# A change to a kernel

A Trainium2 kernel in raw Bass. Each change is traced through the code before it is run; then its result is given, and at the end why.

## The inputs

From the reference program:

~~~python
kernel_name = 'mk_adaln_attn_ffn_d1_seqx_r4_589c89'
~~~

The reference program's inputs, by name, type and shape:

~~~text
x: float32 [8, 512, 256]
fside_16xSxS_0: float32 [16, 512, 512]
cond_64: float32 [8, 64]
mask_BxS_bk0: bool [8, 512]
L0_cond_g_in: float32 [256]
L0_cond_null_attn_bias: float32 [16]
L0_cond_Wq: float32 [256, 1024]
L0_cond_Wkv: float32 [256, 128]
L0_cond_Wo: float32 [1024, 256]
L0_cond_g_out: float32 [256]
L0_attn_Wq: float32 [256, 256]
L0_attn_bq: float32 [256]
L0_attn_Wdown: float32 [256, 64]
L0_attn_bdown: float32 [64]
L0_attn_Wup: float32 [64, 512]
L0_attn_bup: float32 [512]
L0_attn_Wout: float32 [256, 256]
L0_attn_bout: float32 [256]
L0_cond2_wt: float32 [8, 256]
L0_cond2_wg: float32 [8, 64]
L0_cond2_w_gate: float32 [8, 256, 128]
L0_cond2_w_up: float32 [8, 256, 128]
L0_cond2_w_down: float32 [8, 128, 256]
L0_cond2_sw_gate: float32 [256, 256]
L0_cond2_sw_up: float32 [256, 256]
L0_cond2_sw_down: float32 [256, 256]
L0_ffn_in_proj_w: float32 [768, 256]
L0_ffn_in_proj_b: float32 [768]
L0_ffn_out_proj_w: float32 [256, 256]
L0_ffn_out_proj_b: float32 [256]
L0_ffn_ln1_g: float32 [256]
L0_ffn_ln1_b: float32 [256]
L0_ffn_ln2_g: float32 [256]
L0_ffn_ln2_b: float32 [256]
L0_ffn_w_group: float32 [256, 4]
L0_ffn_b_group: float32 [4]
L0_ffn_w_expert: float32 [4, 256, 2]
L0_ffn_b_expert: float32 [4, 2]
L0_ffn_w1: float32 [8, 256, 512]
L0_ffn_b1: float32 [8, 512]
L0_ffn_w2: float32 [8, 512, 256]
L0_ffn_b2: float32 [8, 256]
~~~

## The kernel

This version passes the check below. Parts that the changes do not touch are left out, as marked.

~~~python
from contextlib import ExitStack
import numpy as np
import concourse.bass as bass
from concourse import mybir
F32 = mybir.dt.float32
F32R = mybir.dt.float32r
I32 = mybir.dt.int32
U8 = mybir.dt.uint8
BF16 = mybir.dt.bfloat16
ALU = mybir.AluOpType
ACT = mybir.ActivationFunctionType
AX = mybir.AxisListType.X
P = 128
NB = 8
S = 512
NT = 4
D = 256
H = 16
DH = 64
NN = NB * NT
EPS = 1e-5
NEG = -1.0e30
CAUSAL = [0, 128, 384, 768, 1280]
VN = DH + H
HB = 32
LOTS = ([(0, 0), (0, 1), (1, 1)], [(kt, 2) for kt in range(3)], [(kt, 3) for kt in range(4)])
E8, M = 8, 128
NS_E = 2 * NN + E8
CAP = NN * P
F = 512
NS_H = NN + E8 - 1
ROW = D + 2
class Dry:
    def op(self, *a, **k):
        return self
# ... lines 36 to 38 left out
    def value_load(self, *a, **k):
        return 0
class Counts:
    def __init__(self, nc, ctx):
        self.nc, self.ctx = nc, ctx
        self.sem, self.value, self.real = {}, {}, False
        self.idle, self.over, self.count, self.landed = {True: [], False: []}, set(), {}, []
        self.born, self.part = {}, 0
    def begin(self, name):
        idle = self.idle[name[:2] == "i_"]
        self.sem[name] = idle.pop(0) if idle else self._new()
        self.value[name] = {}
        self.born[name] = self.part
    def _new(self):
        i = len(self.count)
        self.count[i] = 0
        return (i, self.ctx.enter_context(self.nc.semaphore(f"s{i}")))
    def did(self, name, *key):
        step = 16 if name[:2] in ("d_", "i_") else 1
        if not self.real:
            if name not in self.sem:
                self.begin(name)
            assert name not in self.over, name
            i = self.sem[name][0]
            self.count[i] += step
            assert key not in self.value[name], (name, key)
            self.value[name][key] = self.count[i]
        return self.sem[name][1], step
    def mark(self):
        self.landed.append([(name, *list(v)[-1]) for name, v in self.value.items() if name[:2] in ("d_", "i_")])
    def retire(self, last, kept=()):
        for name in list(self.sem):
            if name not in self.over and self.born[name] <= last and not name.startswith(kept):
                self.over.add(name)
                self.idle[name[:2] == "i_"].append(self.sem[name])
class Waits:
    def __init__(self, e, counts):
        self.e, self.c, self.seen = e, counts, {}
    def wait_ge(self, *conds):
        if not self.c.real:
            return
        want = {}
        flat = list(conds)
        while flat:
            x = flat.pop(0)
            if isinstance(x, list):
                flat = x + flat
            elif x is not None:
                i, sem = self.c.sem[x[0]]
                v = self.c.value[x[0]][x[1:]]
                if v > max(self.seen.get(i, 0), want.get(i, (0, 0))[0]):
                    want[i] = (v, sem)
        for i, (v, sem) in want.items():
            self.e.wait_ge(sem, v)
            self.seen[i] = v
class Cell:
    def __init__(self, ap, *over):
        self.ap, self.over = ap, list(over)
class Use:
    def __init__(self, i, cell):
        self.i, self.ap, self.room = i, cell.ap, cell.over
class Ring:
    def __init__(self, cells):
        self.cells = [c if isinstance(c, Cell) else Cell(c) for c in cells]
        self.n, self.taken = 0, {}
    def take(self, key, *over):
        if key not in self.taken:
            i = self.n % len(self.cells)
            self.n += 1
            self.taken[key] = Use(i, self.cells[i])
            self.cells[i].over = list(over)
        return self.taken[key]
    def of(self, key):
        return self.taken[key] if key in self.taken else Use(0, self.cells[0])
class Arena:
    def __init__(self, nc, start, end):
        self.nc, self.start, self.pos, self.end = nc, start, start, end
    def __call__(self, name, shape, dt=F32):
        size = int(np.prod(shape[1:])) * mybir.dt.size(dt)
        at = (self.pos + 31) // 32 * 32
        self.pos = at + size
        assert self.pos <= self.end, (name, self.pos, self.end)
        return self.nc.alloc_sbuf_tensor_at(name, list(shape), dt, offset=at)
class Spaces:
    def __init__(self, *arenas):
        self.arenas = arenas
    def __call__(self, name, shape, dt=F32):
        size = int(np.prod(shape[1:])) * mybir.dt.size(dt)
        for a in self.arenas:
            if (a.pos + 31) // 32 * 32 + size <= a.end:
                return a(name, shape, dt)
        raise AssertionError((name, size, [a.end - a.pos for a in self.arenas]))
def at(name, *key):
    return (name, *key)
def merge(*streams):
    done, out = [0] * len(streams), []
    total = max(n for _, n in streams)
    for k in range(1, total + 1):
        for i, (g, n) in enumerate(streams):
            while done[i] < n * k // total:
                done[i] += 1
                out += next(g, [])
    for g, _ in streams:
        for x in g:
            out += x
    return out
def weave(*streams):
    done = [0] * len(streams)
    total = max(n for _, n in streams)
    for k in range(1, total + 1):
        out = []
        for i, (g, n) in enumerate(streams):
            while done[i] < n * k // total:
                done[i] += 1
                out += next(g, [])
        yield out
    rest = [x for g, _ in streams for part in g for x in part]
    if rest:
        yield rest
def cols(t):
    return t[tuple(slice(None) for _ in t.shape)]
def heads(ap, d=16):
    return ap.rearrange("p (h d) -> p h d", d=d)
SEG = [0, 130, 386, 772]
TURNED = [384 * t for t in range(NT)]
ALL = [(0, 129), (129, 386), (386, 771), (771, 1284)]
def nulls(rows):
    return rows.rearrange("p j (a b) -> p j a b", a=2)[:, :, :, 128:130]
def turned(ap, kt):
    if kt == NT - 1:
        return ap[:, TURNED[kt] + kt * P:TURNED[kt] + NT * P]
    return ap[:, 0:NT * 384].rearrange("p (t c) -> p t c", c=384)[:, kt:NT, kt * P:(kt + 1) * P]
def of_pair(ap, p):
    return ap[:, :, 2 * p:2 * p + 2].rearrange("p (a b) j -> p j a b", a=2)
def pre_steps(b):
    yield [("ln_x", b)]
    yield [("norm_x", b)]
    yield [("turn_x", b, 0)]
    yield [("turn_x", b, 1)]
    yield [("keys", b)]
    yield [("vals", b)]
def head_front(b, t):
    yield [("q2", b, t)]
    yield [("kv2", b, t)]
def head_middle(b, t):
    for u in range(4):
        yield [("hs", b, t, u)]
    yield [("hs_soft", b, t)]
    yield [("hs_sum", b, t)]
    for u in range(4):
        yield [("hv", b, t, u)]
    yield [("hv_end", b, t)]
def head_back(b, t):
    yield [("turn_o", b, t)]
    yield []
    yield [("x1", b, t)]
def head_steps(b):
    yield [("turn_h", b, 0)]
    yield [("turn_h", b, 1)]
    yield [("lat", b)]
    for i in range(NT + 3):
        parts = []
        if i >= 3:
            parts.append((head_back(b, i - 3), 3))
        if i < NT:
            parts.append((head_front(b, i), 2))
        if 1 <= i <= NT:
            parts.append((head_middle(b, i - 1), 11))
        yield from weave(*parts)
def last_heads():
    b = NB - 1
    start = [[("turn_h", b, 0)], [("turn_h", b, 1)], [("lat", b)]]
    start += [x for t in range(2) for x in head_front(b, t)]
    one = list(weave((head_middle(b, 0), 11), (head_middle(b, 1), 11), (head_front(b, 2), 2))) + list(head_front(b, 3))
    two = list(weave((head_middle(b, 2), 11), (head_middle(b, 3), 11), (head_back(b, 0), 3), (head_back(b, 1), 3)))
    return start, one, two, list(weave((head_back(b, 2), 3), (head_back(b, 3), 3)))
CLEARS = 32
FOLD_AT = 4
HROWS = 6
def order_one():
    out = [("ln_x", 0), ("norm_x", 0), ("fold_key",), ("turn_x", 0, 0), ("turn_x", 0, 1), ("keys", 0), ("vals", 0),
           ("queries", 0, 0), ("rest",)]
    half = H // 2
    last = NB * half
    def step(m):
        new, old, done = m < last, 1 <= m <= last, 2 <= m <= last + 1
        n, o, d = [(x // half, x % half) for x in (m, m - 1, m - 2)]
        score = lambda t: [("score", *n, t)] if new else []
        soft = lambda t: [("soft", *n, t)] if new else []
        turn = lambda *lots: [("turn_p", o[0], 2 * o[1] + j, lot) for j, lot in lots] if old else []
        x = [("values", *d)] if done else []
        yield x + ([("causal", m)] if m < half else []) + score(0) + ([("divide", *d)] if done else [])
        yield turn((0, 0), (0, 1)) + ([("nulls", *n)] if new else []) + soft(0)
        yield ([("normal", *o)] if old else []) + ([("queries", (m + 1) // half, (m + 1) % half)] if m + 1 < last else [])
        yield score(1)
        yield turn((0, 2), (1, 0)) + soft(1) + ([("spread", *o)] if old else [])
        x = [("project", *d)] if done else []
        end = done and d[1] == half - 1
        yield x + ([("pn_turn", d[0])] if end else [])
        yield score(2)
        yield turn((1, 1), (1, 2)) + soft(2) + ([("null", d[0], 0)] if end else [])
        yield [("null", d[0], 1), ("norm_o", d[0], 0)] if end else []
        yield score(3) + ([("norm_o", d[0], 1)] if end else [])
        yield [("turn_r", *o)] if old else []
        yield soft(3)
    side, hd = [], None
    for m in range(last + 2):
        if m >= half and m - half < CLEARS:
            out.append(("clear", m - half))
        if m == FOLD_AT:
            out.append(("fold_value",))
        if m % half == 1 and m // half + 1 < NB:
            side.append([pre_steps(m // half + 1), 0.18, 0.0])
        if m >= half + 2 and (m - 2) % half == 0:
            if hd:
                out += [y for part in hd[0] for y in part]
            hd = [head_steps((m - 2) // half - 1), 0.6, 0.0]
            side.append(hd)
        for x in step(m):
            out += x
            for s in side:
                s[2] += s[1]
                while s[2] >= 1.0:
                    s[2] -= 1.0
                    out += next(s[0], [])
    out += [y for part in hd[0] for y in part]
    return out, [y for stage in last_heads() for part in stage for y in part]
def setup_one(k, nc, ins):
    k.split = (k.hi - 160000) // 32 * 32
    sb, top = Arena(nc, k.base, k.split), Arena(nc, k.split, k.hi)
    k.order1, k.tail1 = order_one()
    k.xin = sb("xin", [P, NT, D])
    k.gin = top("w_gin", [P, 2])
    k.wq = top("w_wq", [P, 2, 1024])
    k.wk = sb("w_wk", [P, 2, 2, DH])
    k.wvn = sb("w_wvn", [P, 2, VN])
    k.nk = sb("w_nk", [P, DH])
    k.nb = sb("w_nb", [P, NT, H])
    k.nv = sb("w_nv", [P, 1])
    k.mrow = Ring([sb(f"mrow{i}", [P, S], U8) for i in range(2)])
    k.mneg = Ring([sb(f"mneg{i}", [P, S], BF16) for i in range(2)])
    k.mone1 = sb("mone1", [P, P], BF16)
    k.bias = top("bias", [P, H, 1280])
    k.wo = top("w_wo", [P, 8, D])
    k.gout = top("w_gout", [P, 2])
    k.awq = sb("w_awq", [P, 2, D])
    k.bq = sb("w_bq", [P, D])
    k.wd = sb("w_wd", [P, 2, DH])
    k.bd = sb("w_bd", [DH, 1])
    k.wup = sb("w_wup", [DH + 1, 512])
    k.wout = sb("w_wout", [P, 2, D])
    k.bout = sb("w_bout", [P, D])
    k.tmpA = sb("prod", [P, 3072])
    k.nvwo = sb("nvwo", [2 * HB, D])
    k.xnT = Ring([top(f"xnT{i}", [P, 2, S]) for i in range(2)])
    k.qT = Ring([top(f"qT{i}", [P, S]) for i in range(2)])
    k.oTT = Ring([top(f"oTT{i}", [P, S]) for i in range(2)])
    k.kz = Ring([top(f"kz{i}", [P, S]) for i in range(2)])
    k.vt = Ring([top(f"vt{i}", [P, NT, DH]) for i in range(2)])
    k.snl = Ring([sb(f"snl{i}", [P, NT, H]) for i in range(2)])
    k.pb = Ring([top(f"pb{i}", [P, 2, 1284]) for i in range(2)])
    k.ptb = Ring([top(f"ptb{i}", [P, 1664]) for i in range(2)])
    k.mst = Ring([sb(f"mst{i}", [P, 2, 2, NT]) for i in range(4)])
    k.rcb = Ring([sb(f"rcb{i}", [P, H, NT]) for i in range(2)])
    k.rcw = Ring([top("rcw", [P, NT, P])])
    k.rsb = Ring([top("rsb", [P, S])])
    k.pnn = Ring([sb(f"pnn{i}", [P, 2, 2, HB]) for i in range(2)])
    k.pnT = sb("pnT", [2 * HB, 2 * P])
    k.hn = sb("hn", [P, NT, D])
    k.hT = sb("hT", [P, 2, S])
    k.latT = sb("latT", [DH + 1, S])
    k.qs = Ring([sb(f"qs{i}", [P, D]) for i in range(3)])
    k.kvs = Ring([sb(f"kvs{i}", [P, 2, D]) for i in range(3)])
    k.sc = Ring([sb(f"sc{i}", [P, D]) for i in range(2)])
    k.sm = Ring([sb(f"sm{i}", [P, 3, H]) for i in range(2)])
    obs = [sb(f"ob{i}", [P, D]) for i in range(2)]
    k.obs = obs
    k.ob = Ring(obs)
    k.ob.cells[0].over = [at("nvwo_mm", 0)]
    k.zt = top("zt", [P, D])
    k.oT = Ring([sb(f"oT{i}", [P, 2, P]) for i in range(2)])
    k.xr = Ring([sb(f"xr{i}", [P, D]) for i in range(2)])
    k.prod = Ring([k.tmpA[:, i * 1024:(i + 1) * 1024] for i in range(3)])
    for cell in k.prod.cells:
        cell.over = [at("wn1", 0), at("wn1", 1)]
    for step, *key in k.order1 + k.tail1:
        if step in ("hs", "hv"):
            k.prod.take((step, *key), at(step + "_r", *key))
    k.lnx = ln_tiles(sb, "lnx", 1)
    k.early_exp = top("early_exp", [P, NT])
    k.nmr, k.minus = sb("nmr", [P, NT]), sb("minus", [P, NT])
    k.lno = ln_tiles(sb, "lno", 2)
    k.nvb = obs[0][:, :].rearrange("p (c h) -> p c h", c=8)
    k.rS = Ring([k.ps[:, i, :] for i in (0, 1, 2, 3)])
    k.rM = Ring([k.ps[:, i, :] for i in (4, 7)])
    k.acc = [k.ps[:, i, :] for i in (5, 6)]
def ln_tiles(sb, tag, n):
    return [dict(st=sb(f"{tag}st{i}", [P, NT, 6]), mv=sb(f"{tag}mv{i}", [P, NT, 2]),
                 ve=sb(f"{tag}ve{i}", [P, NT]), rs=sb(f"{tag}rs{i}", [P, NT])) for i in range(n)]
def sync_one(k, sp, w):
    ins, did = k.ins, k.c.did
    xv = ins["x"].rearrange("b (t p) d -> b p t d", p=P)
    wkv = ins["cond_wkv"].rearrange("(c p) n -> p c n", p=P)
    def once(name, dst, src):
        sp.dma_start(dst, src).then_inc(*did("d_" + name, 0))
    once("ident", cols(k.ident), ins["c_ident"])
    sp.dma_start(cols(k.xin), xv[0]).then_inc(*did("d_xin", 0))
    once("gin", cols(k.gin), ins["g_in"])
    once("nk", cols(k.nk), ins["cond"][0:1, :].broadcast_to([P, DH]))
    for j in range(2):
        sp.dma_start(k.wk[:, :, j, :], wkv[:, :, 0:DH]).then_inc(*did("d_wk", j))
    once("wv", k.wvn[:, :, 0:DH], wkv[:, :, DH:2 * DH])
    once("wq", cols(k.wq), ins["cond_wq"].rearrange("(c p) n -> p c n", p=P))
    once("nb", cols(k.nb), ins["null_bias"].rearrange("(o n h) -> o n h", o=1, n=1).broadcast_to([P, NT, H]))
    sync_one_steps(k, sp, w, k.order1)
def sync_rest(k, sp):
    ins, did = k.ins, k.c.did
    nvc = ins["cond"][1:2, :].rearrange("a d -> d a")
    def once(name, dst, src):
        sp.dma_start(dst, src).then_inc(*did("d_" + name, 0))
    load_bias(k, sp, 1)
    once("wo", cols(k.wo), ins["cond_wo"].rearrange("(c p) n -> p c n", p=P))
    load_bias(k, sp, 2)
    for j in range(2):
        sp.dma_start(k.nv[DH * j:DH * j + DH, :], nvc).then_inc(*did("d_nv", j))
    for g in range(3, 8):
        load_bias(k, sp, g)
    once("gout", cols(k.gout), ins["g_out"])
    once("awq", cols(k.awq), ins["attn_wq"].rearrange("(c p) n -> p c n", p=P))
    once("bq", cols(k.bq), row(ins["attn_bq"]))
    once("wd", cols(k.wd), ins["attn_wdown"].rearrange("(c p) n -> p c n", p=P))
    once("bdn", cols(k.bd), ins["attn_bdown"].rearrange("(n o) -> n o", o=1))
    sp.dma_start(k.wup[0:DH, :], ins["attn_wup"]).then_inc(*did("d_wup", 0))
    sp.dma_start(k.wup[DH:DH + 1, :], ins["attn_bup"].rearrange("(o n) -> o n", o=1)).then_inc(*did("d_wup", 1))
    once("wout", cols(k.wout), ins["attn_wout"].rearrange("(c p) n -> p c n", p=P))
    once("bout", cols(k.bout), row(ins["attn_bout"]))
def sync_one_steps(k, sp, w, order):
    ins, did = k.ins, k.c.did
    xv = ins["x"].rearrange("b (t p) d -> b p t d", p=P)
    for step, *key in order:
        if step == "keys":
            b = key[0]
            m8 = k.mrow.of(b)
            w.wait_ge(m8.room)
            sp.dma_start(m8.ap[:, :], ins["mask"][b:b + 1, :].bitcast(U8).broadcast_to([P, S])).then_inc(*did(f"d_mrow{b % 2}", b))
            if b + 1 < NB:
                w.wait_ge(at("turn_x", b, 0), at("turn_x", b, 1))
                sp.dma_start(cols(k.xin), xv[b + 1]).then_inc(*did("d_xin", b + 1))
        elif step == "rest":
            sync_rest(k, sp)
        elif step == "clear":
            w.wait_ge(at("zero", 0))
            n = HROWS * P
            rows = k.xhd.rearrange("a b -> (a b)").rearrange("(n d) -> n d", d=D)
            for i in range(key[0], E8 * CAP * ROW // (D * n), CLEARS):
                sp.dma_start(rows[i * n:(i + 1) * n, :].rearrange("(n p) d -> p n d", p=P),
                             k.zt[:, :].unsqueeze(1).broadcast_to([P, HROWS, D])).then_inc(*did("d_zh", i))
        elif step == "x_last":
            for t in range(NT):
                sp.dma_start(x1_tile(k, NB - 1, t), ins["x"][NB - 1, t * P:(t + 1) * P, :]).then_inc(*did("d_xl", t))
        elif step == "turn_o" and key[0] < NB - 1:
            b, t = key
            x = k.xr.of((b, t))
            w.wait_ge(x.room)
            sp.dma_start(x.ap[:, :], ins["x"][b, t * P:(t + 1) * P, :]).then_inc(*did(f"d_xr{t % 2}", b, t))
        elif step == "x1":
            b, t = key
            w.wait_ge(at("x1", b, t))
            sp.dma_start(k.x1d[b * NT + t], x1_tile(k, b, t)).then_inc(*did(f"d_x1_{t % 2}", b, t))
def tensor_one(k, pe, w, order):
    did, ident = k.c.did, k.ident
    for step, *key in order:
        if step == "turn_x":
            b, c = key
            m = k.rM.take(("turn_x", b, c), at("xnT", b, c))
            w.wait_ge(at("d_ident", 0), m.room)
            for t in range(NT):
                w.wait_ge(at("norm_x", b, t))
                i = pe.transpose(m.ap[:, t * P:(t + 1) * P], k.xin[:, t, c * P:(c + 1) * P], ident[:, :])
            i.then_inc(*did("turn_x", b, c))
        elif step == "keys":
            b = key[0]
            m = k.rM.take(("keys", b), at("kcp", b))
            xn = k.xnT.of(b)
            w.wait_ge(at("xnT", b, 0), at("xnT", b, 1), at("d_wk", 1), m.room)
            for c in range(2):
                i = pe.matmul(m.ap, k.wk[:, c, :, :], xn.ap[:, c, :], start=(c == 0), stop=(c == 1))
            i.then_inc(*did("kmm", b))
        elif step == "vals":
            b = key[0]
            m = k.rM.take(("vals", b), at("vcp", b), at("snl", b))
            xn = k.xnT.of(b)
            w.wait_ge(at("xnT", b, 0), at("xnT", b, 1), at("d_wv", 0), at("wnull", 0), at("wnull", 1), m.room)
            for t in range(NT):
                for c in range(2):
                    i = pe.matmul(m.ap[:, t * VN:(t + 1) * VN], xn.ap[:, c, t * P:(t + 1) * P], k.wvn[:, c, :],
                                  start=(c == 0), stop=(c == 1))
            i.then_inc(*did("vmm", b))
        elif step == "fold_value":
            m = k.rM.take(("fold",), at("nvwo", 0))
            w.wait_ge(at("nvb", 15), at("d_wo", 0), m.room)
            for c in range(8):
                for u in range(2):
                    i = pe.matmul(m.ap[HB * u:HB * u + HB, 0:D], k.nvb[:, c, :], k.wo[:, c, :], start=(c == 0), stop=(c == 7),
                                  tile_position=(0, HB * u))
            i.then_inc(*did("nvwo_mm", 0))
        elif step == "queries":
            b, p = key
            m = k.rM.take(("queries", b, p), at("qcp", b, p))
            xn = k.xnT.of(b)
            w.wait_ge(at("xnT", b, 0), at("xnT", b, 1), at("d_wq", 0), m.room)
            for c in range(2):
                i = pe.matmul(m.ap, k.wq[:, c, p * P:(p + 1) * P], xn.ap[:, c, :], start=(c == 0), stop=(c == 1))
            i.then_inc(*did("qmm", b, p))
            k.qT.take((b, p), at("S", b, p, NT - 1, 1))
        elif step == "score":
            b, p, t = key
            n = P * (t + 1)
            ms = [k.rS.take(("S", b, p, t, j), at("ttr", b, p, t, j)) for j in range(2)]
            k.pb.take((b, p), at("T", b, 2 * p + 1, 2), at("pnn", b, p))
            q, kz, mn = k.qT.of((b, p)), k.kz.of(b), k.mneg.of(b)
            w.wait_ge(at("qcp", b, p), at("kcp", b), at("maskm", b), at("mone1", 1), [m.room for m in ms])
            for j in range(2):
                pe.matmul(ms[j].ap[:, 0:n], k.mone1[DH * j:DH * j + DH, :], mn.ap[DH * j:DH * j + DH, 0:n],
                          start=True, stop=False, tile_position=(DH * j, 0))
            for j in range(2):
                pe.matmul(ms[j].ap[:, 0:n], q.ap[DH * j:DH * j + DH, t * P:(t + 1) * P], kz.ap[DH * j:DH * j + DH, 0:n],
# ... lines 466 to 494 left out
        elif step == "project":
            b, p = key
            o = k.oTT.of((b, p))
            w.wait_ge(at("oc", b, p), at("d_wo", 0))
            if p == 0 and b:
                w.wait_ge([at("norm_o", b - 1, t) for t in range(NT)])
            for t in range(NT):
                i = pe.matmul(k.acc[t // 2][:, t % 2 * D:(t % 2 + 1) * D], o.ap[:, t * P:(t + 1) * P], k.wo[:, p, :],
                              start=(p == 0 and t % 2 == 0), stop=False, skip_group_check=True)
            i.then_inc(*did("wo", b, p))
        elif step == "pn_turn":
# ... lines 506 to 511 left out
            i.then_inc(*did("pnT_t", b))
        elif step == "null" and key[1] == 0:
            b = key[0]
            w.wait_ge(at("pnT", b), at("nvwo", 0))
# ... lines 516 to 543 left out
        elif step == "kv2":
# ... lines 545 to 547 left out
            pe.matmul(m.ap, k.latT[:, t * P:(t + 1) * P], k.wup[:, :], start=True, stop=True).then_inc(*did("kv2", b, t))
        elif step == "turn_o":
            b, t = key
            m = k.rM.take(("turn_o", b, t), at("oT", b, t))
            o = k.ob.of((b, t))
            w.wait_ge(at("hv_n", b, t), m.room)
# ... lines 554 to 564 left out
def vector_one(k, dv, w, order):
    did = k.c.did
    rM, rS = k.rM, k.rS
    for step, *key in order:
# ... lines 569 to 598 left out
        elif step == "vals":
# ... lines 600 to 606 left out
            dv.scalar_tensor_tensor(sn.ap[:, :, :], m3[:, :, DH:VN], -1.0, k.nb[:, :, :], ALU.mult, ALU.subtract).then_inc(*did("snl", b))
        elif step == "score":
            b, p, t = key
            n = P * (t + 1)
# ... lines 611 to 655 left out
        elif step == "q2":
            b, t = key
            q = k.qs.take((b, t), [product_done("hs", b, t, u) for u in range(4)])
            w.wait_ge(at("q2", b, t), at("d_bq", 0), q.room)
            dv.tensor_tensor(q.ap[:, :], rM.of(("q2", b, t)).ap[:, 0:D], k.bq[:, :], ALU.add).then_inc(*did("q2b", b, t))
        elif step in ("hs", "hv"):
            b, t, u = key
            if u:
                product_sum(k, dv, w, step, b, t, u - 1)
            if on_dve(step, b, u):
                product(k, dv, w, step, b, t, u)
        elif step == "hs_soft":
            b, t = key
            product_sum(k, dv, w, "hs", b, t, 3)
            s, sm = k.sc.of((b, t)), k.sm.take((b, t), at("hv_n", b, t))
            s3 = heads(s.ap[:, :])
# ... lines 672 to 674 left out
            dv.tensor_tensor(s3, s3, sm.ap[:, 0, :].unsqueeze(2).broadcast_to([P, H, H]), ALU.subtract).then_inc(*did("hs_d", b, t))
        elif step == "hs_sum":
            b, t = key
            s, sm = k.sc.of((b, t)), k.sm.of((b, t))
# ... lines 679 to 681 left out
            dv.reciprocal(sm.ap[:, 2, :], sm.ap[:, 1, :]).then_inc(*did("hs_c", b, t))
        elif step == "hv_end":
            b, t = key
            product_sum(k, dv, w, "hv", b, t, 3)
            o3, sm = heads(k.ob.of((b, t)).ap[:, :]), k.sm.of((b, t))
            w.wait_ge(at("hv_r", b, t, 3), at("hs_c", b, t))
# ... lines 688 to 693 left out
def ln_stats(k, dv, w, tag, key, n, srcs):
    did = k.c.did
    for i, s in enumerate(srcs):
        dv.bn_stats(n["st"][:, i, :], s).then_inc(*did(tag + "_st", *key, i))
    for i in range(len(srcs)):
        w.wait_ge(at(tag + "_st", *key, i))
        dv.bn_aggr(n["mv"][:, i, :], n["st"][:, i, :]).then_inc(*did(tag + "_ag", *key, i))
    w.wait_ge(at(tag + "_ag", *key, len(srcs) - 1))
    dv.tensor_scalar(n["ve"][:, 0:len(srcs)], n["mv"][:, 0:len(srcs), 1], EPS, None, ALU.add).then_inc(*did(tag + "_ve", *key))
def x1_tile(k, b, t):
    return k.ex1[:, b * NT + t, :] if b == NB - 1 else k.xr.of((b, t)).ap[:, :]
def on_dve(step, b, u):
    return b == NB - 1 and u % 2 == (0 if step == "hs" else 1)
def product_done(step, b, t, u):
    return at(step + ("_mv" if on_dve(step, b, u) else "_mg"), b, t, u)
def product(k, e, w, step, b, t, u):
    pv = k.prod.of((step, b, t, u))
    if step == "hs":
        q3, k3 = heads(k.qs.of((b, t)).ap[:, :]), heads(k.kvs.of((b, t)).ap[:, 0, :])
        out = pv.ap.rearrange("p (h g d) -> p h g d", h=4, g=H)
# ... lines 714 to 721 left out
def product_sum(k, dv, w, step, b, t, u):
    pv = k.prod.of((step, b, t, u))
    if step == "hs":
        dst = k.sc.take((b, t), at("hs_s", b, t), [product_done("hv", b, t, i) for i in range(4)])
        src = pv.ap.rearrange("p (h g d) -> p h g d", h=4, g=H)
    else:
        dst = k.ob.take((b, t), at("oT_t", b, t))
        src = pv.ap.rearrange("p (h d g) -> p h d g", h=4, g=H)
    w.wait_ge(product_done(step, b, t, u), dst.room)
    dv.tensor_reduce(heads(dst.ap[:, :])[:, 4 * u:4 * u + 4, :], src, AX, ALU.add).then_inc(*k.c.did(step + "_r", b, t, u))
def load_bias(k, e, g):
    fv = k.ins["fside"].rearrange("h (t p) k -> t p h k", p=P)
    for t in range(NT):
        e.dma_start(k.bias[:, 2 * g:2 * g + 2, CAUSAL[t]:CAUSAL[t + 1]],
                    fv[t][:, 2 * g:2 * g + 2, 0:P * (t + 1)]).then_inc(*k.c.did(f"d_bias{g}", t))
def scalar_one(k, ac, w, order):
    did = k.c.did
    rM, rS = k.rM, k.rS
    for step, *key in order:
# ... lines 741 to 820 left out
        elif step == "kv2":
            b, t = key
            kv = k.kvs.take((b, t), [product_done(x, b, t, i) for x in ("hs", "hv") for i in range(4)])
            m4 = rM.of(("kv2", b, t)).ap.rearrange("p (g i d) -> p g i d", g=H, i=2)
            w.wait_ge(at("kv2", b, t), kv.room)
            ac.activation(heads(kv.ap[:, 0, :]), m4[:, :, 0, :], ACT.Copy).then_inc(*did("kv2c", b, t, 0))
            ac.activation(kv.ap[:, 1, :].rearrange("p (d g) -> p g d", g=H), m4[:, :, 1, :], ACT.Copy).then_inc(*did("kv2c", b, t, 1))
        elif step == "hs_soft":
            b, t = key
            s = k.sc.of((b, t))
            w.wait_ge(at("hs_d", b, t))
            ac.activation(s.ap[:, :], s.ap[:, :], ACT.Exp, scale=0.25).then_inc(*did("hs_e", b, t))
        elif step == "turn_o":
            b, t = key
            ot = k.oT.take((b, t), at("wout", b, t))
            w.wait_ge(at("oT_t", b, t), ot.room)
            ac.activation(ot.ap[:, :, :], rM.of(("turn_o", b, t)).ap[:, 0:D].rearrange("p (c k) -> p c k", c=2),
                          ACT.Copy).then_inc(*did("oT", b, t))
def gpsimd_one(k, po, w, order):
    did = k.c.did
    for step, *key in order:
# ... lines 842 to 856 left out
        elif step == "null":
            n = k.lno[key[1]]
            w.wait_ge(at("lno_ve", *key), at("mhalf", 0))
            po.tensor_tensor(n["rs"][:, 0:2], n["ve"][:, 0:2], k.mhalf[:, 0:2], ALU.pow).then_inc(*did("lno_rs", *key))
        elif step == "clear" and key[0] == 0:
            po.memset(k.zt[:, :], 0.0).then_inc(*did("zero", 0))
        elif step in ("hs", "hv"):
            b, t, u = key
            if not on_dve(step, b, u):
                product(k, po, w, step, b, t, u)
        elif step == "x_last":
            w.wait_ge(at("d_xl", NT - 1))
            for t in range(NT):
                x = x1_tile(k, NB - 1, t)
                po.tensor_tensor(x, x, k.bout[:, :], ALU.add).then_inc(*did("xb", NB - 1, t))
        elif step == "turn_o" and key[0] < NB - 1:
            b, t = key
            x = k.xr.take((b, t), at(f"d_x1_{t % 2}", b, t))
            w.wait_ge(at(f"d_xr{t % 2}", b, t), at("d_bout", 0))
            po.tensor_tensor(x.ap[:, :], x.ap[:, :], k.bout[:, :], ALU.add).then_inc(*did("xb", b, t))
GB = NB // 2
GT = GB * NT
LOT = ((0, 3 * NT), (3 * NT, NN - NT), (NN - NT, NN))
LAST = len(LOT) - 1
def lot(b):
    return [g for g, (n0, n1) in enumerate(LOT) if n0 <= b * NT < n1][0]
def routes(g):
    return [("r_lgc", g), ("r_soft", g), ("r_rank", g), ("r_cnt", g), ("r_oh", g), ("count", g)]
SENT = (1, 1, 2, 1, 2, 2, 1, 2, 0, 2, 1)
def order_tail():
    start, one, two, end = last_heads()
    turns = [("r_init",)] + [(x, b) for b in range(NB - 1) for x in ("r_turn", "r_score", "r_back")]
    rows = [[("scatter", n) for n in range(*lots)] for lots in LOT]
# ... lines 890 to 893 left out
    for n, part in enumerate(one):
# ... lines 895 to 901 left out
    for n, part in enumerate(two):
        out += part + chain[:1]
        chain = chain[1:]
        if n % 4 != 3:
            out.append(next(share))
        out += early[:SENT[n]]
        early = early[SENT[n]:]
    out += chain
    for part in end:
# ... lines 911 to 916 left out
def order_two(share):
    out = [("mha_load",)] + share + [("expert", j) for j in range(4)] + [(x, g) for x in ("gate", "places") for g in range(len(LOT))]
    return out + [x for j in range(4, NS_E // 2 + 3) for x in
                  ([("expert", j)] + ([("keep", j // 3 - 2)] if j % 3 == 0 and 0 <= j // 3 - 2 < NB else []))]
def setup_two(k, nc, ins):
    sb, low = Arena(nc, k.split, k.hi), Arena(nc, k.base + 17 * 1024, k.split)
    k.tail, share = order_tail()
    k.exc, k.inc = [None] * len(LOT), [None] * len(LOT)
    k.order2 = order_two(share)
    k.yd = nc.dram_tensor("y_scratch", [NN, P, D], F32).ap()
    k.yed = nc.dram_tensor("ye_scratch", [NS_E * P, D], F32).ap()
# ... lines 928 to 930 left out
    k.before = sb("ew_before", [P, E8, E8])
# ... lines 932 to 986 left out
def pairs_of(j):
    return slice(2 * j * P, 2 * (j + 1) * P)
def route_ring(k, b):
    return k.rR if b < NB - 1 else k.rM
def sync_two(k, sp, w, order):
    did, ins = k.c.did, k.ins
    def load(name, i, dst, src):
        sp.dma_start(dst, src).then_inc(*did("d_" + name, i))
    for step, *key in order:
# ... lines 996 to 1029 left out
        elif step == "shared":
            i = key[0]
            if i >= 3 and i % 2 == 1:
                b = (i - 3) // 2
                w.wait_ge(at("sh_y", b, 1))
# ... lines 1035 to 1045 left out
def tensor_two(k, pe, w, order):
    did, ident = k.c.did, k.ident
    for step, *key in order:
# ... lines 1049 to 1060 left out
        elif step == "r_score":
            b = key[0]
            m = route_ring(k, b).take(("score", b), at("e_lgT", b))
            w.wait_ge(at("e_xT", b, 1), at("d_router", 3), m.room)
            for c in range(2):
# ... lines 1066 to 1087 left out
        elif step == "shared":
            i = key[0]
            if i < 2 * NB:
# ... lines 1091 to 1097 left out
                x.then_inc(*did("sh_mm", i))
            if i >= 3 and i % 2 == 1:
                b = (i - 3) // 2
                for v in range(2):
# ... lines 1102 to 1222 left out
def wide8(t, n):
    return t.unsqueeze(1).broadcast_to([P, n, E8])
# ... lines 1225 to 1312 left out
def route(k, dv, w, step, g):
    did = k.c.did
    n0, n1 = LOT[g]
    GT = n1 - n0
# ... lines 1317 to 1351 left out
def scalar_two(k, ac, w, order):
    did = k.c.did
    for step, *key in order:
# ... lines 1355 to 1362 left out
        elif step == "r_score":
            b = key[0]
            l = k.lgT.take(b, at("e_lgb", b))
            w.wait_ge(at("e_lg", b), at("e_csc", 0), l.room)
            ac.activation(l.ap[:, :], route_ring(k, b).of(("score", b)).ap[0:E8, :], ACT.Identity, bias=k.cs[:, b:b + 1], scale=0.5).then_inc(*did("e_lgT", b))
        elif step == "r_soft":
            g = key[0]
# ... lines 1370 to 1372 left out
        elif step == "shared":
            i = key[0]
            if i < 2 * NB:
                l = k.lk.take(i, at("sh_ml", i))
                w.wait_ge(at("sh_mm", i), l.room)
                ac.activation(l.ap[:, 0, :], k.rG.of(("sh", i)).ap, ACT.Copy, scale=0.01).then_inc(*did("sh_lk", i))
            if i >= 3 and i % 2 == 1:
                b = (i - 3) // 2
                y = k.yb.take(b, at(f"d_yd{b % 2}", b))
# ... lines 1382 to 1413 left out
            def fetch(n):
                x = k.exs.of(n)
                w.wait_ge(at("gix", 0), at("i_sc", NN - 1, 1), x.room)
                for u in range(2):
                    po.indirect_dma_start(x.ap[:, u, :], None, k.xed,
                                          bass.IndirectOffsetOnAxis(ap=k.gix[:, 2 * n + u:2 * n + u + 1], axis=0)).then_inc(*did(f"i_exs{n % 4}", n, u))
# ... lines 1420 to 1425 left out
SLOTS = 8 * G4
LEAD = 12
def fetch_steps(b):
    return {2: [("p_x", b), ("p_gather", b, 0)], 4: [("p_gather", b, 1)], 7: [("p_blend", b, 0), ("p_gather", b, 2)],
            13: [("p_blend", b, 1), ("p_gather", b, 3)], 21: [("p_blend", b, 2)], 25: [("p_blend", b, 3)], 26: [("p_keep", b)]}
TURN, QK, VAL = (-1, 1), ((6, 8), (12, 14), (20, 22), (28, 30)), (16, 18, 24, 26)
FT, FO = (7, 15, 17, 23), (10, 32, 34, 36)
FT_LAST, FO_LAST = (7, 9, 15, 17), (16, 18, 22, 26)
FIRST = SLOTS - LEAD
def spread(b, steps):
    return [[x for at_, part in steps if at_ == SLOTS * b + s for x in part] for s in range(SLOTS)]
def prepared(b):
    steps = [(SLOTS * (b - 1) + TURN[c], [("p_turn", b, c)]) for c in range(2)]
    steps += [(SLOTS * (b - 1) + QK[g][i], [("p_qk", b, g, i)]) for g in range(G4) for i in range(2)]
    return steps + [(SLOTS * (b - 1) + VAL[t], [("p_v", b, t)]) for t in range(NT)]
def finished(b):
    ft, fo = (FT_LAST, FO_LAST) if b == NB - 2 else (FT, FO)
    steps = [(SLOTS * (b + 1) + ft[t], [("f_load", b, t), ("f_bias", b, t), ("f_turn", b, t)]) for t in range(NT)]
    steps += [(SLOTS * (b + 1) + fo[t], [("f_out", b, t)]) for t in range(NT)]
    return steps + [(SLOTS * (b + 1) + fo[t] + 1, [("f_norm", b, t)]) for t in range(NT)]
def period(b):
# ... lines 1447 to 1456 left out
    for s in range(SLOTS):
        g, t, half = s // 8, s % 8 // 2, s % 2
        n = SLOTS * b + s
        i = n + LEAD
        if 0 <= b < NB and i < SLOTS * NB:
            out[s].append(("m_st", b, g, t, 1 - half))
        elif b == NB - 1 and half == 0:
            out[s] += [("m_st", b, g, t, 1), ("m_st", b, g, t, 0)]
        if 0 <= i < SLOTS * NB:
            out[s].append(("m_max",) + score(i))
        v = n - 3
        if v >= 0 and v % 2 == 0 and v // 32 < NB:
            out[s].append(("m_av", v // 32, v % 32 // 8, v % 8 // 2))
            if v % 8 == 6:
                out[s].append(("m_of", v // 32, v % 32 // 8))
        if s % 8 == 3 and 0 <= n - 11 < 32 * NB:
            out[s].append(("m_back", (n - 11) // 32, (n - 11) % 32 // 8))
        if s % 8 == 4 and 0 <= n + 4 < 32 * NB:
            out[s].append(("m_split", (n + 4) // 32, (n + 4) % 32 // 8))
        if s % 8 == 5 and 0 <= n + 3 < 32 * NB:
            out[s].append(("m_neg", (n + 3) // 32, (n + 3) % 32 // 8))
        out[s] += more[s]
    load = [x for e in range(E8) for x in (("g_w1", e), ("g_w2", e))] + [("g_b1",)]
    for i, x in enumerate(load):
        if i // 4 == b - 1:
            out[4 + 8 * (i % 4)].append(x)
    if b == NB - 2:
        out[30].append(("h_tables",))
    if b == NB - 1:
        out[3].append(("h_load", 0))
        out[17].append(("h_load", 1))
        for i in range(HLOT[0][1] // NT):
            for j, x in enumerate(("h_turn", "h_score", "h_back")):
                out[6 + 3 * i + j].append((x, i))
        out[25].append(("h_gate", 0))
        out[27].append(("h_count", 0))
    if b < 0:
        del out[:FIRST]
    if b == NB:
        del out[4:]
        out[2].append(("h_turn", NB - 2))
        out.append(last_rows(iter([("h_scatter", n) for n in range(*HLOT[0])])))
    return [x for part in out for x in part]
def score(i):
    return i // SLOTS, i % SLOTS // 8, i % 8 // 2, i % 2
def place(b, g, t, half):
    return SLOTS * b + 8 * g + 2 * t + half
def last_rows(lots):
    b = NB - 1
    some = lambda n: [next(lots) for _ in range(n)]
    out = [("h_score", b - 1)] + [("f_turn", b, t) for t in range(NT)] + [("h_back", b - 1)]
    out += [("f_bias", b, 2)] + some(3) + [("f_bias", b, 3)] + some(6) + [("f_out", b, 0)] + some(1)
    out += [("f_out", b, 1), ("h_gate", 1), ("f_norm", b, 0)] + some(1)
    out += [("f_out", b, 2), ("f_norm", b, 1)] + some(1) + [("f_out", b, 3), ("f_norm", b, 2), ("f_norm", b, 3)]
    return out + [("h_turn", b), ("h_count", 1)] + list(lots) + [("h_scatter", n) for n in range(*HLOT[1])]
def order_three():
    out = [("m_init",)] + [x for part in fetch_steps(0).values() for x in part]
    out += [("m_fill",), ("p_turn", 0, 0), ("p_turn", 0, 1), ("p_x", 1)]
    out += [("p_qk", 0, 0, 0), ("p_qk", 0, 0, 1), ("p_gather", 1, 0), ("p_qk", 0, 1, 0), ("p_qk", 0, 1, 1), ("p_gather", 1, 1)]
    out += [("p_v", 0, 0), ("p_v", 0, 1), ("m_banks",)] + period(-1)
    for b in range(NB + 1):
        out += period(b)
    out += [("h_score", NB - 1), ("h_back", NB - 1), ("h_gate", HLAST), ("h_count", HLAST)]
    return out + [("h_scatter", n) for n in range(*HLOT[HLAST])] + [("h_slots",)]
# ... lines 1521 to 1577 left out
def tile_norm(k, t):
    n = k.lnm[0]
    return dict(st=n["st"][:, t:t + 1, :], mv=n["mv"][:, t:t + 1, :], ve=n["ve"][:, t:t + 1], rs=n["rs"][:, t:t + 1])
def band(ap, j):
    return ap[32 * j:32 * j + 32]
def sync_three(k, sp, w, order):
    did, ins = k.c.did, k.ins
    for step, *key in order:
        if step == "p_x":
            b = key[0]
            if b:
                w.wait_ge(at("m_tr", b - 1, 1), at("d_myd", b - 1), at(f"d_yd{b % 2}", b))
                sp.dma_start(cols(k.mx), k.yd[b * NT:(b + 1) * NT].rearrange("t p d -> p t d")).then_inc(*did("d_mx", b))
        elif step == "p_qk" and key[2]:
            b, g, _ = key
            qa, qb, kb = k.qa.of((b, g)), k.qb.of((b, g)), k.kb.of((b, g))
# ... lines 1594 to 1606 left out
        elif step == "f_load":
# ... lines 1608 to 1610 left out
            sp.dma_start(z.ap[:, :], k.yd[b * NT + t]).then_inc(*did(f"d_mz{t}", b, t))
        elif step == "f_norm" and key[0] < NB - 2:
            b, t = key
            w.wait_ge(at("m_lb", b, t))
# ... lines 1615 to 1623 left out
def tensor_three(k, pe, w, order):
    did, ident = k.c.did, k.ident
    for step, *key in order:
# ... lines 1627 to 1658 left out
        elif step == "m_st":
            b, g, kt, half = key
            i = place(b, g, kt, 1 - half) + LEAD
            if i < SLOTS * NB:
                scores(k, pe, w, [score(i)], [(b, g, kt, half)])
            elif half:
                if len(k.qE.cells) == 1:
                    k.qE.cells.append(Cell(k.ps[:, 2:4, :], [at("m_max", b, G4 - 1, NT - 1, j) for j in range(2)]))
                scores(k, pe, w, [], [(b, g, kt, 1), (b, g, kt, 0)])
        elif step == "m_banks":
# ... lines 1669 to 1732 left out
def bits(use):
    return use.ap[:, :].bitcast(F32)
def one_bank(ap):
    return ap[:, 0, :] if len(ap.shape) == 3 else ap
def prep_ring(k, what, b, i):
    return k.qP if b == 0 and (what == "turn" or i < 2) else k.qM
def scored(b, g):
    return [at("m_ST", b, g, NT - 1, i) for i in (1, 0)]
def score_ring(k, b, g, t, half):
    return k.qS if place(b, g, t, half) < SLOTS * (NB - 1) + LEAD else k.qL
def rows_ring(k, b):
    return k.qM if b < NB - 1 else k.qF
# ... lines 1745 to 1845 left out
def gpsimd_three(k, po, w, order):
    did = k.c.did
    for step, *key in order:
        if step == "p_gather":
# ... lines 1850 to 1852 left out
            for u in range(2):
# ... lines 1854 to 1856 left out
                po.indirect_dma_start(y.ap[:, :], None, k.yed, bass.IndirectOffsetOnAxis(ap=k.epos[:, n:n + 1], axis=0)).then_inc(*did(f"i_mg{y.i}", b, t, u))
        elif step == "p_qk" and key[2]:
            b, g, _ = key
            z, qa = k.zq.of((b, g)), k.qa.of((b, g))
# ... lines 1861 to 1880 left out
        elif step == "f_out":
# ... lines 1882 to 1884 left out
            po.tensor_tensor(n["rs"][:, 0:1], n["ve"][:, 0:1], k.mhalf[:, 0:1], ALU.pow).then_inc(*did("lnm_rs", b, t))
        elif step == "f_norm" and key[0] < NB - 1:
            b, t = key
            z = k.zb[t].of((b, t))
# ... lines 1889 to 1895 left out
HLOT = ((0, NN - 2 * NT), (NN - 2 * NT, NN - NT), (NN - NT, NN))
HLAST = len(HLOT) - 1
HX, HZ, HG = 10, 6, 4
def hlot(b):
    return max(0, b - (NB - 3))
def count_ring(k, g):
    return k.hX if g == 1 else k.hA
def order_four():
    return [("h_more",)] + [("h_expert", j) for j in range(NS_H + 5)] + [("h_end",)]
def setup_four(k, nc, ins):
# ... lines 1906 to 1938 left out
    k.lnh = ln_tiles(sb, "h_ln", 3)
    free = score(SLOTS * (NB - 1) + LEAD - 2)
    bank = [Cell(k.ps[:, i, :], at("m_max", *free) if i < 2 else None) for i in range(8)]
    for i in (2, 3):
# ... lines 1943 to 1948 left out
    def load(name, i, dst, src):
        sp.dma_start(dst, src).then_inc(*did("d_" + name, i))
# ... lines 1951 to 1974 left out
def tensor_four(k, pe, w, order):
    did, ident = k.c.did, k.ident
    for step, *key in order:
# ... lines 1978 to 1985 left out
        elif step == "h_score":
            b = key[0]
            m, xt = k.hA.take(("score", b), at("h_lgT", b)), k.hxT.of(b)
            w.wait_ge(at("h_xT", b, 1), at("d_gx", 8), at("d_bg", 0), at("d_bx", 0), m.room)
            for c in range(2):
# ... lines 1991 to 2230 left out
def scalar_four(k, ac, w, order):
    did, ins = k.c.did, k.ins
    for step, *key in order:
# ... lines 2234 to 2240 left out
        elif step == "h_score":
            b = key[0]
            l = k.hlgT.take(b, at("h_lgb", b))
            w.wait_ge(at("h_lg", b), at("d_myd", NB - 1), at("m_tr", NB - 1, 1), l.room)
            ac.activation(l.ap[:, :], k.hA.of(("score", b)).ap[0:12, :], ACT.Identity, bias=k.bgx[:, 0:1]).then_inc(*did("h_lgT", b))
        elif step == "h_gate":
            g = key[0]
# ... lines 2248 to 2271 left out
            def fetch(n):
                x = k.hxs.of(n)
                w.wait_ge(at("hgix", 0), at("i_hsc", NN - 1), x.room)
                po.indirect_dma_start(x.ap[:, :], None, k.xhd, bass.IndirectOffsetOnAxis(ap=k.hgix[:, n:n + 1], axis=0)).then_inc(*did(f"i_hxs{n % HX}", n))
# ... lines 2276 to 2296 left out
ONE = frozenset("x_last turn_h lat q2 kv2 hs hs_soft hs_sum hv hv_end turn_o x1".split())
class Kernel:
    def __init__(self, nc, ctx, ins, out):
        self.nc, self.ins, self.out = nc, ins, out
        self.c = Counts(nc, ctx)
        self.fence = ctx.enter_context(nc.semaphore("fence"))
        self.ps = ctx.enter_context(nc.psum_tensor("ps", [P, 8, 512], F32))
        self.x1d = nc.dram_tensor("x1_scratch", [NN, P, D], F32).ap()
        self.x2d = nc.dram_tensor("x2_scratch", [NN, P, D], F32).ap()
        self.x1c = nc.dram_tensor("x1c_scratch", [NN, P, D], F32).ap()
        self.xhd = nc.dram_tensor("xh_scratch", [E8 * CAP, ROW], F32).ap()
        self.xed = nc.dram_tensor("xe_scratch", [E8 * CAP, D], F32).ap()
# ... lines 2309 to 2320 left out
def row(v):
    return v.rearrange("(o n) -> o n", o=1).broadcast_to([P, v.shape[0]])
def sync_program(k, sp, w, part):
    if part == 0:
        sync_one(k, sp, w)
    elif part == 1:
        for x in k.tail + k.order2:
            (sync_one_steps if x[0] in ONE else sync_two)(k, sp, w, [x])
    elif part == 2:
        for x in k.order3:
            (sync_four if x[0][:2] == "h_" else sync_three)(k, sp, w, [x])
    else:
        sync_four(k, sp, w, k.order4)
def tensor_program(k, pe, w, part):
    if part == 0:
        tensor_one(k, pe, w, k.order1)
    elif part == 1:
        for x in k.tail + k.order2:
            (tensor_one if x[0] in ONE else tensor_two)(k, pe, w, [x])
    elif part == 2:
        for x in k.order3:
            (tensor_four if x[0][:2] == "h_" else tensor_three)(k, pe, w, [x])
    else:
        tensor_four(k, pe, w, k.order4)
# ... lines 2345 to 2389 left out
PARTS = 4
HEADS = ("hT", "lat", "q2", "kv2", "hs_", "hv_", "oT", "wout", "xb", "x1", "d_xr", "d_x1")
PROGRAMS = (tensor_program, vector_program, scalar_program, gpsimd_program, sync_program)
def meet(k, e, w, part, sync):
    if sync:
        w.wait_ge(*k.c.landed[part])
    e.drain().then_inc(k.fence, 1)
    e.wait_ge(k.fence, len(PROGRAMS) * (part + 1))
# ... lines 2398 to 2400 left out
        for part in range(PARTS):
# ... lines 2402 to 2409 left out
        def run(program):
            def body(e):
                w = Waits(e, k.c)
                for part in range(PARTS):
                    program(k, e, w, part)
                    if part < PARTS - 1:
                        meet(k, e, w, part, program is sync_program)
            return body
# ... lines 2418 to 2422 left out
def constants():
    before = np.tril(np.ones((8, 8), np.float32), -1)
    wide = lambda v: np.ascontiguousarray(np.broadcast_to(v.astype(np.float32), (P, v.size)))
    return {
        "c_upper": np.triu(np.ones((P, P), np.float32), 1),
        "c_thr": wide(np.arange(2 * NB * NT) * P),
        "c_iota": wide(np.arange(80)),
        "c_place": np.concatenate([wide(np.arange(E8) * CAP), np.arange(P, dtype=np.float32)[:, None]], 1),
        "c_ident": np.eye(P, dtype=np.float32),
        "c_before": np.ascontiguousarray(np.broadcast_to(before, (P, 8, 8))),
    }
def side_by_side(q, key):
    both = np.stack([v.reshape(*v.shape[:-1], H, 16) for v in (q, key)], -2)
    return np.ascontiguousarray(both.reshape(*q.shape[:-1], 2 * D))
# ... lines 2437 to 2464 left out
def kernel(**inputs):
    import concourse.bacc as bacc
    from concourse.bass_utils import run_bass_kernel_spmd
    arrays = layout({k: np.asarray(v) for k, v in inputs.items()})
    nc = bacc.Bacc("TRN2", target_bir_lowering=False, num_devices=1, dynamic_dma_scratch_size=4096)
    ins = {k: nc.dram_tensor("in_" + k, v.shape, mybir.dt.from_np(v.dtype), kind="ExternalInput").ap()
           for k, v in arrays.items()}
    out = nc.dram_tensor("out_y", (NB, S, D), F32, kind="ExternalOutput").ap()
    build(nc, ins, out)
    r = run_bass_kernel_spmd(nc, [{"in_" + k: v for k, v in arrays.items()}], core_ids=[0])
    return r.results[0]["out_y"]
~~~

## The check

Each version is built for the chip and then run in the instruction-level simulator with its race detector on. The run must end, and the outputs must be finite and agree with the reference within bounds. A version can fail by a data race, a semaphore race, a deadlock, NaN or inf, wrong values, a read of memory that it has not written, or a refusal by the build. The simulator fills memory that was never written with NaN and refuses most reads of bytes that still belong to an earlier tile. The race detector takes semaphore waits and drains, with what follows from them, as order. Queue order serves between TensorE's matmuls and transposes, except in the row-tile case below; on another engine it does not order a compute instruction's write after an earlier compute instruction's read, whatever the distance. It also counts as data races, when nothing orders them, two engines on one PSUM bank and 32-partition quadrant, reads included; two matmuls from different row tiles of one tiling mode into one bank and quadrant; and two Pool instructions in which different Q7 cores both read or both write the same 16 partitions, the cores being counted from each operand's start partition. A wait on an engine's compute instruction covers its earlier compute instructions. Most reads of SBUF or PSUM bytes last written under another tensor's name are refused, padding included.

## Change 1, to the kernel above

~~~diff
--- before.py
+++ after.py
@@ -262,7 +262,18 @@
                     s[2] -= 1.0
                     out += next(s[0], [])
     out += [y for part in hd[0] for y in part]
-    return out, [y for stage in last_heads() for part in stage for y in part]
+    return behind_scores(out), [y for stage in last_heads() for part in stage for y in part]
+MIDDLE = frozenset("hs hs_soft hs_sum hv hv_end".split())
+def behind_scores(order):
+    out, held = [], []
+    for x in order:
+        if x[0] in ("hs_soft", "hv_end") or held and x[0] in MIDDLE:
+            held.append(x)
+            continue
+        out.append(x)
+        if x[0] == "score":
+            out, held = out + held, []
+    return out + held
 def setup_one(k, nc, ins):
     k.split = (k.hi - 160000) // 32 * 32
     sb, top = Arena(nc, k.base, k.split), Arena(nc, k.split, k.hi)
~~~

### Trace

1. The hunks.
 - The return line of `order_one` now gives `behind_scores(out)` as the first list. `last_heads()` (tail1) is untouched.
 - New `MIDDLE` names the steps `hs hs_soft hs_sum hv hv_end`.
 - New `behind_scores` holds `hs_soft` and `hv_end`, plus any MIDDLE step met while something is held. It releases them after the next `score`, or at the end of the list.
 - No buffer, bank, semaphore name or shape changes. `k.order1` is read by all engines, so all five programs move together.

2. What is reordered? While `held` is non-empty every MIDDLE step is appended to it, so MIDDLE steps keep their order among themselves. Steps outside MIDDLE (`q2`, `kv2`, `turn_o`, `x1`, and all attention steps) can overtake held ones. `setup_one` takes `k.prod` by walking `k.order1 + k.tail1` for `hs` and `hv`. That subsequence is unchanged, so ring slots 0, 1, 2 rotate as before. The `sc`, `sm` and `ob` takes happen inside MIDDLE steps and also keep their sequence. The rings show no slot mix-up.

3. How often does a `score` come? `step(m)` yields 12 parts, with `score(0..3)` in yields 0, 3, 6 and 9, but only when `new = m < last`, where last = 8*8 = 64. The loop runs m = 0..65, so m = 64 and m = 65 hold no score.

4. How are the head steps spread? `head_steps(b)` has these parts:
 - 3 parts (`turn_h`, `turn_h`, `lat`);
 - i=0: 2 parts;
 - i=1..4: 11 parts each, from `head_middle` (4+1+1+4+1);
 - i=5 and i=6: 3 parts each.
 The total is 3+2+44+6 = 55. The rate is 0.6 a yield, and 8 steps give 96 yields, hence about 57 draws. All 55 are drawn before the flush `out += [y for part in hd[0] ...]`.

5. First trip: m = 10 starts b = 0. Middle t=0 is parts 6..16: `hs` 6..9, `hs_soft` 10, `hs_sum` 11, `hv` 12..15, `hv_end` 16. A score comes every 3 yields, which is 1.8 draws, so `hs_soft` waits at most about two parts for its release. `hs_sum` is held behind it if it arrives before the score.
 Does `turn_o(0,0)` overtake `hv_end(0,0)`? `turn_o(0,0)` belongs to i=3, which begins at part 28, twelve parts after part 16. Several scores lie between, so it does not.

6. A tighter case in the same batch: `hv_end(b,3)` is part 49 and `turn_o(b,3)` is part 53. The four parts between take at least 6 yields, and two scores fall in any 6 yields while m < 64. `hv_end` is therefore released first.
 `kv2(b,t)` needs the products of three tiles earlier. Those are an iteration back, or in the previous batch and long released. Middle batches keep their order wherever a wait crosses.

7. The last batch in order1: `hd` for b = (58-2)//8-1 = 6 starts at m = 58, and number its yields n = 0..95. m = 63 covers n = 60..71, and its last score is in yield 9, n = 69. After that only m = 64 and m = 65 remain (n = 72..95), with no score at all. The draws made after yield n number about 0.6*(n+1): 42 at n = 69, and the 43rd at n = 71. Rounding near 42 cannot move draw 43 ahead of the score in yield 69, because a yield's own steps are put out before its draws.

8. Which parts are those? i=4 is parts 39..49: `hs` u=0..3 of (6,3) are parts 39..42, `hs_soft(6,3)` is 43, `hs_sum` 44, `hv` 45..48, `hv_end` 49. So `hs_soft(6,3)` is held at n = 71 and no later `score` releases it. `hs_sum`, the four `hv` and `hv_end` of (6,3) join it. All of them come out through `return out + held`, at the very end of order1. `turn_o(6,3)` (part 53, about n = 88) and `x1(6,3)` (part 55) are not in MIDDLE, so they stay where they are, ahead of these.

9. Does any engine wait on itself through this inversion? The scalar engine's queue for order1 now has `turn_o(6,3)` before `hs_soft(6,3)`.
 - Scalar `turn_o`: `w.wait_ge(at("oT_t", b, t), ot.room)`. It stops for the tensor engine's transposes of (6,3).
 - Tensor `turn_o`: `w.wait_ge(at("hv_n", b, t), m.room)`. It stops for the normalised output of (6,3). The lines that emit `oT_t` are left out (554–564), but the step is this one and its wait comes before them.
 - Vector `hv_end`: `w.wait_ge(at("hv_r", b, t, 3), at("hs_c", b, t))`. The lines emitting `hv_n` are left out (688–693); they follow that wait, as `hv_n` is what `turn_o` reads from `k.ob`.
 - `hs_c` is incremented by the `dv.reciprocal(sm.ap[:, 2, :], sm.ap[:, 1, :])` of `hs_sum`. Its wait is left out (679–681), but the sums it inverts are those of the exponentials.
 - The exponentials come from scalar `hs_soft`: `ac.activation(... ACT.Exp, scale=0.25).then_inc(*did("hs_e", b, t))`, which now sits behind scalar `turn_o(6,3)`.
 The circle is scalar `turn_o` → tensor `turn_o` → vector `hv_end` → vector `hs_sum` → scalar `hs_soft` → scalar `turn_o`.

10. Could the engine get past a blocked wait? The Trainium skill's PSUM page says the ScalarE, VectorE and GpSimdE queues are strict FIFO, so the later Exp cannot pass the blocked wait. The `hs_sum` wait on the exponentials is unseen.
 Is there a second circle without it? On tensor, `turn_o(6,3)` at m = 65 yield 4 precedes `project(7,7)` and `pn_turn(7)` (yield 5) and `null(7,·)` (yields 7 and 8). Vector meets the `norm_o(7,·)` work of batch 7 before the held `hv_end(6,3)` at the end, and that work needs those sums from tensor. Its lines are left out, yet it points the same way.
 `x1(6,3)` also precedes `hv_end(6,3)` in the list, and the engine that adds `wout` there stalls on tensor.

11. Can it fail earlier in the build? In the dry pass `wait_ge` returns at once and `did` only numbers increments. Each (name, key) still occurs once, so `assert key not in self.value[name]` holds. `retire` runs at part ends, and all held steps are still in part 0. `k.ob.of((6,3))` in tensor `turn_o` gives a default Use if untaken in the dry pass, and the true slot in the real one. The build raises nothing of its own in these lines.

12. Can the fence or tail1 break the circle? `meet` drains after the whole of order1, so the tail starts only once part 0 ends, and it cannot supply `hs_e(6,3)`.
 Data before this point: up to (6,2) every hand-over keeps its semaphore waits, so no race is opened by the reorder.

13. Weighing: the circle on (6,3) does not depend on timing, being fixed by list order and semaphore waits. Nothing earlier is found wrong. The forecast is a deadlock near the end of part 0: scalar would stop at `turn_o(6,3)`, tensor at the same step, and the held softmax would never be reached.

Verdict before the run: it deadlocks (chance of passing: 3 in 100).

### Result

The version deadlocked.

~~~text
DeadlockException: Deadlock detected!
simulate(): machine quiescent with 8 timeline(s) still parked — deadlock:
  Core 0: PE waits for DVE, DVE waits for PE.
  Core 0: PE is stuck at I-5819 (EventSemaphore, just before kernel.py:566): s50 (Sem151) is 27 and must be >= 28. DVE I-18708 (TensorTensor, kernel.py:699) would add 1, but comes 32 instructions after I-18655, where DVE is stuck; 36 more instructions would add to it.
  Core 0: DVE is stuck at I-18655 (TensorCopy, kernel.py:651): s10 (Sem111) is 7 and must be >= 8. PE I-5829 (Matmult, kernel.py:522) would add 1, but comes 9 instructions after I-5819, where PE is stuck; 38 more instructions would add to it.
  Core 0: ACT is stuck at I-26011 (EventSemaphore, just before kernel.py:848): s16 (Sem117) is 27 and must be >= 28. PE I-5821 (Matmult, kernel.py:566) would add 1, but comes 2 instructions after I-5819, where PE is stuck; 49 more instructions would add to it.
  Core 0: PL is stuck at I-28706 (TensorTensor, kernel.py:871): s41 (Sem142) is 14 and must be >= 15. ACT I-27523 (Activation, kernel.py:2251) would add 1, but comes 895 instructions after I-26011, where ACT is stuck; 18 more instructions would add to it.
  Core 0: SP is stuck at I-30989 (DMACopy, kernel.py:418): s51 (Sem152) is 27 and must be >= 28. DVE I-18668 (TensorTensor, kernel.py:704) would add 1, but comes 8 instructions after I-18655, where DVE is stuck; 36 more instructions would add to it.
~~~

## Trying a fix

Steps 7 to 10 found it, step 10's second circle being the reported one: PE I-5819 needs s50 at 28, from I-18708 behind DVE's stop at I-18655; DVE needs s10 at 8, from I-5829 behind I-5819. A repair must hold nothing past the last `score`, leaving that stretch's order intact.

~~~diff
--- before.py
+++ after.py
@@ -267,6 +267,7 @@
 def behind_scores(order):
     out, held = [], []
-    for x in order:
-        if x[0] in ("hs_soft", "hv_end") or held and x[0] in MIDDLE:
+    final = max(i for i, x in enumerate(order) if x[0] == "score")
+    for i, x in enumerate(order):
+        if i < final and (x[0] in ("hs_soft", "hv_end") or held and x[0] in MIDDLE):
             held.append(x)
             continue
~~~

The last `score` empties `held`, and nothing is held afterwards, so `hs_soft(6,3)` through `hv_end(6,3)` again precede `turn_o(6,3)` on every engine. Earlier steps keep the change's order, and the counts of 27 show seven batches' tiles but one getting through. Ring takes and space are unchanged. What remains is a race that the deadlock hid, or a left-out line that relied on list position; semaphore waits on the printed hand-overs make that unlikely. Chance of passing: 92 in 100.

The patched version passed the check.

The run confirms that the order built now ends without a deadlock or a reported race; it was not run on a chip. The patch cures the fault and gives up only the deferral of (6,3), which had no `score` left to follow. "A repair must hold nothing past the last `score`" is too strong: deferring `turn_o` and `x1` with `MIDDLE` also keeps producers first (untested). Reading "counts of 27" as tiles rests on left-out lines.

## Why change 1 failed

The rule comes from the code: in programs that run in order, no increment may be queued behind a wait that depends on it, directly or through other engines. Before the change, parts 43 to 49 stood ahead of `turn_o(6,3)` in the one list that all engines share. A chip would hang too (not run); the Trainium skill's page on debugging hangs lists unsatisfiable waits as a cause.

The trace in hindsight. The forecast was right, with the cause. Steps 7 and 8 decided it and hold: last score at yield 69, `hs_soft(6,3)` drawn at yield 71, `turn_o(6,3)` near yield 88 and left ahead.

Step 6 is off by one in a side remark: `kv2(b,3)` is drawn in i=3 and the products of tile 0 in i=1, two iterations back and not one, which only widens the margin.

Step 9 puts the circle through the scalar Exp and rests partly on left-out `hs_sum` and `hv_end` lines. The message fits that ACT stop but reports the shorter PE and DVE circle, which step 10 sketched from unseen vector lines. DVE stops earlier than the `norm_o` work named there, at a copy likely in `pn_turn`. Both circles are gone in the patched version.

To carry over. When a change defers steps of a shared issue order until some trigger step, count whether the trigger still comes in the closing iterations, and whether a consumer that is not deferred is left ahead of its producer there.
